# A change to a kernel

A Trainium2 kernel in Tile for eight cores. Each change is traced through the code before it is run; then its result is given, and at the end why.

## The inputs

From the reference program:

~~~python
kernel_name = 'mk_vit_tower_d1_tok_img256_r4_be659f'
~~~

The reference program's inputs, by name, type and shape, before any split over the cores:

~~~text
x: bfloat16 [16, 64, 128, 64]
L0_tok_W: bfloat16 [64, 1152]
L0_attn_Wk: bfloat16 [64, 64]
L0_attn_Wq: bfloat16 [64, 64]
L0_attn_Wv: bfloat16 [64, 64]
L0_attn_Wlr: bfloat16 [64, 1]
L0_attn_blr: bfloat16 [1]
L0_attn_Ws: bfloat16 [2, 64, 64]
L0_attn_bs: bfloat16 [2, 64]
L0_ffn_gate_w: bfloat16 [64, 16]
L0_ffn_gate_b: bfloat16 [16]
L0_ffn_w1: bfloat16 [16, 64, 128]
L0_ffn_w2: bfloat16 [16, 64, 128]
L0_ffn_w3: bfloat16 [16, 128, 64]
~~~

## The kernel

This version passes the check below.

~~~python
import math
import ml_dtypes
import numpy as np
from concourse import mybir
from concourse.kernels.custom_comms.operand import DstId, remote_transfer
from concourse.libnrt import (
    TRN2_NUM_CORES_PER_NODE as NODE,
    PhysicalAddress,
    get_dma_mask_from_physical,
    logical_to_physical_core_id,
)
BF = mybir.dt.bfloat16
F16 = mybir.dt.float16
F32 = mybir.dt.float32
ACT = mybir.ActivationFunctionType
OP = mybir.AluOpType
ENG = mybir.EngineType
LR = 0.001
WD = 0.01
EPS_ADAM = 1e-8
LN_EPS = 1e-5
GSCALE = (2.0 / 64.0) * 0.1 * 0.5
NE = 16
NU = 2 * NE
NSEL = 4
def input_shard_spec():
    return {"x": (("core_a", "core_b", "hbm"), None, None, None)}
def _to_first(node_id_4):
    phys = [logical_to_physical_core_id(lg, node_id_4, trn_type="TRN2") for lg in range(NODE)]
    plan = {}
    for lg, ps in enumerate(phys):
        pd = phys[lg - lg % 8]
        plan[ps] = (lg % 8, pd, get_dma_mask_from_physical(ps, pd), [
            get_dma_mask_from_physical(p, pd) for p in phys[lg - lg % 8 : lg - lg % 8 + 8]
        ])
    return plan
C_ID, C_CEN, C_J, C_DFT, C_TIE, C_END = 0, 128, 256, 384, 400, 416
def _consts():
    c = np.zeros((128, C_END), np.float32)
    c[:, C_ID : C_ID + 128] = np.eye(128)
    blk = np.kron(np.eye(2), np.ones((64, 64))) / 64.0
    c[:, C_CEN : C_CEN + 128] = np.eye(128) - blk
    c[:, C_J : C_J + 128] = blk
    for g in range(2):
        for f in range(9):
            for p in range(16):
                ang = 2.0 * math.pi * f * p / 16.0
                c[64 * g + f, C_DFT + p] = math.cos(ang) / 4.0
                c[64 * g + 9 + f, C_DFT + p] = -math.sin(ang) / 4.0
    c[:, C_TIE : C_TIE + 16] = -np.arange(16) * 2.0**-20
    return c.astype(np.float16)
def _sel():
    c = np.zeros((32, NSEL, 128), np.float32)
    for e in range(NSEL):
        for b in range(2):
            c[16 * b + e, e, 64 * b : 64 * b + 64] = 1.0
    return c.reshape(32, -1).astype(np.float16)
def kernel(tc, ins, outs):
    nc = tc.nc
    out = outs[0]
    x = ins["x"]
    W = ins["L0_tok_W"]
    Ws = ins["L0_attn_Ws"]
    consts_d = nc.inline_tensor(_consts(), name="consts_tab")
    sel_d = nc.inline_tensor(_sel(), name="sel_tab")
    V, S, P, T = nc.vector, nc.scalar, nc.gpsimd, nc.tensor
    H = [slice(0, 512), slice(512, 1024)]
    HALF = [slice(0, 64), slice(64, 128)]
    with (
        tc.sbuf_pool(name="const", bufs=1) as cp,
        tc.sbuf_pool(name="work", bufs=1) as wp,
        tc.sbuf_pool(name="rot", bufs=2) as rp,
        tc.manual_schedule(engines={ENG.PE, ENG.Activation, ENG.DVE, ENG.Pool}),
    ):
        def ct(shape, name, dt=BF):
            return cp.tile(shape, dt, name=name)
        wt = ct([128, 32, 64], "wt")
        cst = ct([128, C_END], "cst", F16)
        S.dma_start(out=cst[:], in_=consts_d[:, :])
        for g in range(2):
            nc.sync.dma_start(
                out=wt[64 * g : 64 * g + 18, :, :],
                in_=W[32 * g : 32 * g + 32, :].rearrange("d (r c) -> r d c", c=64),
            )
        xt = ct([128, 136, 64], "xt")
        xv = x.rearrange("b c t v -> (b c) t v")
        cuts = [0, 40, 72, 104, 128]
        for a, b in zip(cuts[:-1], cuts[1:]):
            nc.sync.dma_start(out=xt[:, a:b, :], in_=xv[:, a:b, :])
        wc = ct([128, 5, 64], "wc")
        wlr = ct([128, 1], "wlr")
        bsc = ct([128, 2], "bsc")
        blr = ct([128, 1], "blr")
        gw = ct([128, 16], "gw")
        gb = ct([128, 16], "gb")
        for b in range(2):
            S.dma_start(out=wc[HALF[b], 0, :], in_=ins["L0_attn_Wk"][:, :])
        S.preload_act_table_set("natural_log_exp_and_others")
        bdw = ct([128, 5, 128], "bdw")
        got = ct([128, 8, 512], "got")
        gotb = [ct([128, 8, 256], f"gotb{b}") for b in range(2)]
        junk = ct([128, 512], "junk")
        V.memset(junk[:].bitcast(mybir.dt.uint32), 0)
        P.memset(bdw[:], 0.0)
        for b in range(2):
            P.dma_start(out=wc[HALF[b], 3:5, :], in_=Ws.rearrange("l d e -> d l e"))
        for b in range(2):
            P.dma_start(out=wlr[HALF[b], :], in_=ins["L0_attn_Wlr"][:, :])
        for b in range(2):
            P.dma_start(out=wc[HALF[b], 2, :], in_=ins["L0_attn_Wv"][:, :])
        for b in range(2):
            P.dma_start(out=wc[HALF[b], 1, :], in_=ins["L0_attn_Wq"][:, :])
        for b in range(2):
            P.dma_start(out=bsc[HALF[b], :], in_=ins["L0_attn_bs"].rearrange("l d -> d l"))
        P.dma_start(
            out=blr[:], in_=ins["L0_attn_blr"].rearrange("(a o) -> a o", a=1).to_broadcast([128, 1])
        )
        for b in range(2):
            P.dma_start(out=gw[HALF[b], :], in_=ins["L0_ffn_gate_w"][:, :])
        P.dma_start(
            out=gb[:],
            in_=ins["L0_ffn_gate_b"].rearrange("(a e) -> a e", a=1).to_broadcast([128, 16]),
        )
        w1t = ct([128, NE, 128], "w1t")
        w2t = ct([128, NE, 128], "w2t")
        w3t = ct([128, NE, 64], "w3t")
        selt = ct([32, NSEL, 128], "selt", F16)
        def late_loads():
            P.dma_start(out=selt[:], in_=sel_d[:, :].rearrange("q (e m) -> q e m", m=128))
            for t, n in ((w1t, "L0_ffn_w1"), (w2t, "L0_ffn_w2")):
                for b in range(2):
                    P.dma_start(out=t[HALF[b], :, :], in_=ins[n].rearrange("e d h -> d e h"))
            P.dma_start(out=w3t[:], in_=ins["L0_ffn_w3"].rearrange("e h o -> h e o"))
        ident = cst[:, C_ID : C_ID + 128]
        cen = cst[:, C_CEN : C_CEN + 128]
        jmat = cst[:, C_J : C_J + 128]
        epsc = ct([128, 1], "epsc", F32)
        V.memset(epsc[:], LN_EPS)
        identb = ct([128, 128], "identb")
        V.tensor_copy(out=identb[:], in_=ident)
        nj = ct([128, 128], "nj")
        V.tensor_scalar_mul(out=nj[:], in0=jmat, scalar1=-1.0)
        i2 = ct([64, 128], "i2")
        V.tensor_copy(out=i2[:, 0:64], in_=ident[0:64, 0:64])
        V.tensor_copy(out=i2[:, 64:128], in_=ident[0:64, 0:64])
        weff = ct([128, 16, 64], "weff", F16)
        WkW1 = ct([128, 128], "WkW1")
        W2T = ct([128, 128], "W2T")
        WkT = ct([128, 128], "WkT")
        h16 = wp.tile([128, 1024], F16, name="h16")
        xn = wp.tile([128, 1024], F16, name="xn")
        q16 = wp.tile([128, 1024], F16, name="q16")
        qlo = wp.tile([128, 1024], F16, name="qlo")
        xq = wp.tile([128, 1024], F16, name="xq")
        s1q = wp.tile([128, 1024], F16, name="s1q")
        s2q = wp.tile([128, 1024], F16, name="s2q")
        hhi = wp.tile([128, 1024], F16, name="hhi")
        hlo = wp.tile([128, 1024], F16, name="hlo")
        xn2 = wp.tile([128, 1024], BF, name="xn2")
        with tc.psum_pool(name="pacc", bufs=1) as pacc:
            acc = [pacc.tile([128, 512], F32, name=f"acc{n}") for n in range(2)]
            with tc.psum_pool(name="pw", bufs=1) as pw:
                wps = [pw.tile([128, 512], F32, name=f"wps{g}") for g in range(2)]
                warm = pw.tile([128, 512], F32, name="warm")
                for _ in range(9):
                    T.matmul(warm[:], lhsT=junk[:, 0:128], rhs=junk[:], start=True, stop=True)
                for g in range(2):
                    for d in range(32):
                        for b in range(2):
                            T.matmul(
                                wps[g][HALF[b], 16 * d : 16 * d + 16],
                                lhsT=wt[64 * g : 64 * g + 18, d, :],
                                rhs=cst[64 * g : 64 * g + 18, C_DFT : C_DFT + 16],
                                start=True,
                                stop=True,
                                tile_position=(64 * g, 64 * b),
                            )
                for _ in range(3):
                    T.matmul(warm[:], lhsT=junk[:, 0:128], rhs=junk[:], start=True, stop=True)
                for g in range(2):
                    src = wps[g][:].rearrange("q (d p) -> q d p", p=16)
                    dst = weff[:, :, 32 * g : 32 * g + 32].rearrange("q p d -> q d p")
                    if g == 0:
                        V.tensor_copy(out=dst, in_=src)
                    else:
                        S.activation(out=dst, in_=src, func=ACT.Copy)
                def stage1(*qs, ps=range(16)):
                    for p in ps:
                        for b in range(2):
                            for q in qs:
                                n, k = divmod(q, 2)
                                o = 1 - b if n == 1 else b
                                t0 = 32 * q + p
                                T.matmul(
                                    acc[n][HALF[o], 256 * k : 256 * k + 256],
                                    lhsT=weff[HALF[b], p, :],
                                    rhs=xt[HALF[b], t0 : t0 + 25 : 8, :],
                                    start=(p == 0 and k == 0),
                                    stop=(p == 15),
                                    tile_position=(64 * b, 64 * o),
                                    skip_group_check=True,
                                )
                stage1(0)
                for b in range(2):
                    P.tensor_copy(out=bdw[HALF[b], :, HALF[b]], in_=wc[HALF[b], :, :])
                Wk, Wq, Wv, W1, W2 = (bdw[:, i, :] for i in range(5))
                wkv = ct([128, 128], "wkv", F16)
                P.tensor_sub(out=wkv[:], in0=Wk, in1=Wv)
                wlr_rep = ct([128, 128], "wlr_rep")
                P.memset(wlr_rep[:], 0.0)
                for b in range(2):
                    P.tensor_copy(
                        out=wlr_rep[HALF[b], HALF[b]], in_=wlr[HALF[b], :].to_broadcast([64, 64])
                    )
                bcol = ct([128, 2], "bcol", F32)
                P.tensor_copy(out=bcol[:], in_=bsc[:])
                hbcol = ct([128, 2], "hbcol", F32)
                P.tensor_scalar_mul(out=hbcol[:], in0=bsc[:], scalar1=0.5)
                hblr = ct([128, 1], "hblr", F32)
                P.tensor_scalar_mul(out=hblr[:], in0=blr[:], scalar1=0.5)
                late_loads()
                nbd = ct([128, 2, 128], "nbd", F16)
                P.memset(nbd[:], 0.0)
                k_tm = wp.tile([128, 8, 2, 65], BF, name="k_tm")
                x1_tm = wp.tile([128, 8, 2, 65], BF, name="x1_tm")
                P.memset(k_tm[:, :, :, 64:65], 1.0)
                P.memset(x1_tm[:, :, :, 64:65], 1.0)
                wdec = ct([128, 2, 65], "wdec", F32)
                P.tensor_scalar_mul(out=wdec[:, :, 0:64], in0=wc[:, 3:5, :], scalar1=1.0 - LR * WD)
                P.tensor_scalar_mul(out=wdec[:, :, 64], in0=bsc[:], scalar1=1.0 - LR * WD)
                bdg = ct([128, 32], "bdg")
                P.memset(bdg[:], 0.0)
                for b in range(2):
                    P.tensor_copy(out=bdg[HALF[b], 16 * b : 16 * b + 16], in_=gw[HALF[b], :])
                for b in range(2):
                    P.memset(gotb[b][:], 0.0)
                gbias = ct([128, 16], "gbias", F32)
                P.tensor_add(out=gbias[:], in0=gb[:], in1=cst[:, C_TIE : C_TIE + 16])
                def spin(t, k):
                    for _ in range(k):
                        T.matmul(t[:], lhsT=junk[:, 0:128], rhs=junk[:], start=True, stop=True)
                def center(n):
                    T.matmul(
                        acc[n][:], lhsT=nj[:], rhs=h16[:, H[n]], start=False, stop=True,
                        skip_group_check=True,
                    )
                    t = rp.tile([128, 512], F16, name="sq")
                    S.activation(out=t[:], in_=acc[n][:], func=ACT.Square)
                    return t
                def rstd(pv):
                    lv = rp.tile([128, 512], F32, name="lv")
                    S.activation(out=lv[:], in_=pv[:], func=ACT.Ln, bias=epsc[:])
                    rs = rp.tile([128, 512], F32, name="rs")
                    S.activation(out=rs[:], in_=lv[:], func=ACT.Exp, scale=-0.5)
                    return rs
                stage1(1, 2)
                V.tensor_copy(
                    out=xt[:, 128:136, :], in_=xt[:, 127:128, :].to_broadcast([128, 8, 64])
                )
                S.activation(out=h16[:, H[0]], in_=acc[0][:], func=ACT.Copy)
                stage1(3, ps=range(8))
                sq0 = center(0)
                stage1(3, ps=range(8, 13))
                pv0 = pw.tile([128, 512], F32, name="pv0")
                T.matmul(pv0[:], lhsT=jmat, rhs=sq0[:], start=True, stop=True)
                rs = rstd(pv0)
                stage1(3, ps=range(13, 16))
                V.tensor_copy(out=h16[:, H[1]], in_=acc[1][:])
                V.tensor_mul(out=xn[:, H[0]], in0=acc[0][:], in1=rs[:])
                tp = pw.tile([128, 2, 128], BF, name="tp", tag="wps1")
                T.transpose(tp[:, 0, :], Wk, identb)
                T.transpose(tp[:, 1, :], W2, identb)
                kk = pw.tile([128, 128], F32, name="kk")
                V.tensor_copy(out=WkT[:], in_=tp[:, 0, :])
                V.tensor_copy(out=W2T[:], in_=tp[:, 1, :])
                warm2 = pw.tile([128, 512], F32, name="warm2", tag="wps0")
                sq1 = center(1)
                spin(warm2, 2)
                T.matmul(kk[:], lhsT=WkT[:], rhs=W1, start=True, stop=True)
                V.tensor_copy(out=WkW1[:], in_=kk[:])
                pv1 = pw.tile([128, 512], F32, name="pv1", tag="pv0")
                T.matmul(pv1[:], lhsT=jmat, rhs=sq1[:], start=True, stop=True)
                spin(warm2, 4)
                rs = rstd(pv1)
                S.preload_act_table_set("silu_and_others")
                V.tensor_mul(out=xn[:, H[1]], in0=acc[1][:], in1=rs[:])
            with tc.psum_pool(name="pp", bufs=6) as pp:
                def mm(name, dt=F32):
                    if dt == BF:
                        return pp.tile([128, 8, 128], BF, name=name, tag="mm")
                    return pp.tile([128, 512], F32, name=name, tag="mm")
                x1 = wp.tile([128, 1024], BF, name="x1")
                gg = wp.tile([128, 1024], BF, name="gg")
                da1 = wp.tile([128, 1024], BF, name="da1")
                da2 = wp.tile([128, 1024], BF, name="da2")
                da1_tm = wp.tile([128, 8, 128], BF, name="da1_tm")
                da2_tm = wp.tile([128, 8, 128], BF, name="da2_tm")
                def two(name):
                    return [rp.tile([128, 512], BF, name=name) for _ in range(2)]
                s1, s2, th, d1, d2 = map(two, ("s1", "s2", "th", "d1", "d2"))
                def f_a1(n):
                    t = mm("a1")
                    T.matmul(t[:], lhsT=WkW1[:], rhs=xn[:, H[n]], start=True, stop=True)
                    return t
                def fwd1(n):
                    a1 = f_a1(n)
                    pk = mm("pk")
                    T.matmul(pk[:], lhsT=Wk, rhs=xn[:, H[n]], start=True, stop=True)
                    S.activation(out=s1[n][:], in_=a1[:], func=ACT.Silu, bias=bcol[:, 0:1])
                    V.tensor_add(out=x1[:, H[n]], in0=pk[:], in1=s1[n][:])
                def alr(n):
                    pl = mm("pl")
                    T.matmul(pl[:], lhsT=wlr_rep[:], rhs=xn[:, H[n]], start=True, stop=True)
                    S.activation(out=th[n][:], in_=pl[:], func=ACT.Tanh, bias=hblr[:], scale=0.5)
                def fwd2(n):
                    a2 = mm("a2")
                    T.matmul(a2[:], lhsT=W2, rhs=x1[:, H[n]], start=True, stop=True)
                    S.activation(out=s2[n][:], in_=a2[:], func=ACT.Silu, bias=bcol[:, 1:2])
                    return a2
                def dsilu(out_, a_, l):
                    S.activation(
                        out=out_[:], in_=a_[:], func=ACT.Derivative_silu, bias=bcol[:, l : l + 1]
                    )
                def ktm(n):
                    kt = mm("kt")
                    for j in range(4):
                        T.matmul(
                            kt[:, 128 * j : 128 * j + 128],
                            lhsT=xn[:, 512 * n + 128 * j : 512 * n + 128 * j + 128],
                            rhs=Wk, start=True, stop=True,
                        )
                    V.tensor_copy(
                        out=k_tm[:, 4 * n : 4 * n + 4, :, 0:64],
                        in_=kt[:].rearrange("q (j b d) -> q j b d", j=4, b=2),
                    )
                def pe_tr(src, n, name):
                    t = mm(name, BF)
                    for j in range(4):
                        T.transpose(
                            t[:, j, :], src[:, 512 * n + 128 * j : 512 * n + 128 * j + 128], identb
                        )
                    return t
                pes = []
                def err_a(n):
                    pe = mm("pe")
                    pes.append(pe)
                    T.matmul(pe[:], lhsT=wkv[:], rhs=xn[:, H[n]], start=True, stop=False)
                    T.matmul(pe[:], lhsT=identb, rhs=s1[n][:], start=False, stop=False)
                def err_b(n):
                    T.matmul(pes[n][:], lhsT=identb, rhs=s2[n][:], start=False, stop=True)
                    V.scalar_tensor_tensor(
                        out=gg[:, H[n]], in0=th[n][:], scalar=1.0, in1=pes[n][:],
                        op0=OP.add, op1=OP.mult,
                    )
                def x1tm(n):
                    t = pe_tr(x1, n, "xtr")
                    V.tensor_copy(
                        out=x1_tm[:, 4 * n : 4 * n + 4, :, 0:64],
                        in_=t[:, 0:4, :].rearrange("q j (b d) -> q j b d", b=2),
                    )
                def back1(n):
                    pd = mm("pd")
                    T.matmul(pd[:], lhsT=identb, rhs=gg[:, H[n]], start=True, stop=False)
                    T.matmul(pd[:], lhsT=W2T[:], rhs=da2[:, H[n]], start=False, stop=True)
                    V.tensor_mul(out=da1[:, H[n]], in0=pd[:], in1=d1[n][:])
                mine = wp.tile([64, 2, 65], BF, name="mine")
                def grad(l, xx, dd):
                    pg = mm("pg")
                    for i in range(16):
                        j, b = divmod(i, 2)
                        T.matmul(
                            pg[0:64, 0:65], lhsT=dd[:, j, HALF[b]], rhs=xx[:, j, b, :],
                            start=(i == 0), stop=(i == 15),
                        )
                    V.tensor_copy(out=mine[:, l, :], in_=pg[0:64, 0:65])
                fwd1(0)
                fwd1(1)
                alr(0)
                err_a(0)
                alr(1)
                a2_0 = fwd2(0)
                ktm(0)
                a2_1 = fwd2(1)
                S.preload_act_table_set("derivative_silu_and_others")
                ktm(1)
                err_a(1)
                err_b(0)
                err_b(1)
                dsilu(d2[0], a2_0, 1)
                dsilu(d2[1], a2_1, 1)
                x1tm(0)
                a1 = f_a1(0)
                dsilu(d1[0], a1, 0)
                V.tensor_mul(out=da2[:, H[0]], in0=gg[:, H[0]], in1=d2[0][:])
                a1 = f_a1(1)
                dsilu(d1[1], a1, 0)
                x1tm(1)
                V.tensor_mul(out=da2[:, H[1]], in0=gg[:, H[1]], in1=d2[1][:])
                def da2tm(n):
                    t = pe_tr(da2, n, "tda")
                    S.activation(
                        out=da2_tm[:, 4 * n : 4 * n + 4, :], in_=t[:, 0:4, :], func=ACT.Copy
                    )
                def da1tm(n):
                    t = pe_tr(da1, n, "tda")
                    V.tensor_copy(out=da1_tm[:, 4 * n : 4 * n + 4, :], in_=t[:, 0:4, :])
                back1(0)
                da2tm(0)
                back1(1)
                da2tm(1)
                da1tm(0)
                da1tm(1)
                grad(1, x1_tm, da2_tm)
                grad(0, k_tm, da1_tm)
                S.preload_act_table_set("silu_and_others")
                every = wp.tile([64, 8, 130], BF, name="every")
                with tc.collective(
                    replica_groups=[list(range(8))], shared_outs=[every[:]], sems=1
                ) as cc:
                    (recv,) = cc.sems
                    inc = cc.remote_dma_broadcast_einops(
                        every[:], mine[:].rearrange("p l c -> p (l c)"), remote_sem=recv,
                        repeat="R p f -> S p R f",
                    )
                    cc.wait_inc(recv, inc, acquire=[every[:]])
                pqs = []
                for n in range(2):
                    pq = mm("pq")
                    pqs.append(pq)
                    T.matmul(pq[:], lhsT=Wq, rhs=xn[:, H[n]], start=True, stop=True)
                    S.activation(out=q16[:, H[n]], in_=pq[:], func=ACT.Copy)
                    V.tensor_sub(out=qlo[:, H[n]], in0=pq[:], in1=q16[:, H[n]])
                def spinm(k):
                    t = mm("warm")
                    spin(t, k)
                spinm(2)
                nb = wp.tile([128, 2], F32, name="nb")
                for l in range(2):
                    pgs = mm("pgs")
                    for r in range(8):
                        for b in range(2):
                            T.matmul(
                                pgs[HALF[b], 0:64],
                                lhsT=every[:, r, 65 * l : 65 * l + 64],
                                rhs=identb[0:64, 0:64],
                                start=(r == 0), stop=(r == 7),
                            )
                    for r in range(8):
                        T.matmul(
                            pgs[:, 64:65], lhsT=i2[:], rhs=every[:, r, 65 * l + 64 : 65 * l + 65],
                            start=(r == 0), stop=(r == 7),
                        )
                    gab = rp.tile([128, 65], F32, name="gab")
                    S.activation(out=gab[:], in_=pgs[:, 0:65], func=ACT.Abs)
                    V.tensor_scalar_add(out=gab[:], in0=gab[:], scalar1=EPS_ADAM / GSCALE)
                    V.reciprocal(out=gab[:], in_=gab[:])
                    gs = rp.tile([128, 65], F32, name="gs")
                    V.tensor_mul(out=gs[:], in0=pgs[:, 0:65], in1=gab[:])
                    for b in range(2):
                        s_ = HALF[b]
                        V.scalar_tensor_tensor(
                            out=nbd[s_, l, s_], in0=gs[s_, 0:64], scalar=-LR,
                            in1=wdec[s_, l, 0:64], op0=OP.mult, op1=OP.add,
                        )
                    V.scalar_tensor_tensor(
                        out=nb[:, l : l + 1], in0=gs[:, 64:65], scalar=-LR,
                        in1=wdec[:, l, 64:65], op0=OP.mult, op1=OP.add,
                    )
                def r1(n):
                    a1 = mm("qa1")
                    T.matmul(a1[:], lhsT=nbd[:, 0, :], rhs=q16[:, H[n]], start=True, stop=True)
                    S.activation(out=s1q[:, H[n]], in_=a1[:], func=ACT.Silu, bias=nb[:, 0:1])
                    V.tensor_add(out=xq[:, H[n]], in0=q16[:, H[n]], in1=s1q[:, H[n]])
                def r2(n):
                    a2 = mm("qa2")
                    T.matmul(a2[:], lhsT=nbd[:, 1, :], rhs=xq[:, H[n]], start=True, stop=True)
                    S.activation(out=s2q[:, H[n]], in_=a2[:], func=ACT.Silu, bias=nb[:, 1:2])
                for t in (q16, qlo):
                    for n in range(2):
                        T.matmul(
                            acc[n][:], lhsT=cen, rhs=t[:, H[n]], start=False, stop=True,
                            skip_group_check=True,
                        )
                r1(0)
                r1(1)
                spinm(2)
                r2(0)
                r2(1)
                for t in (s1q, s2q):
                    for n in range(2):
                        T.matmul(
                            acc[n][:], lhsT=cen, rhs=t[:, H[n]], start=False, stop=True,
                            skip_group_check=True,
                        )
                S.preload_act_table_set("natural_log_exp_and_others")
                sqs = []
                for n in (1, 0):
                    if n == 1:
                        V.tensor_copy(out=hhi[:, H[0]], in_=acc[0][:])
                        V.tensor_sub(out=hlo[:, H[0]], in0=acc[0][:], in1=hhi[:, H[0]])
                    sq2 = rp.tile([128, 512], F16, name="sq")
                    sqs.insert(0, sq2)
                    S.activation(out=sq2[:], in_=acc[n][:], func=ACT.Square)
                V.tensor_copy(out=hhi[:, H[1]], in_=acc[1][:])
            with tc.psum_pool(name="pm", bufs=3) as pm:
                def pair(name):
                    return pm.tile([128, 2, 512], F32, name=name, tag="pair")
                dispb = [cp.tile([128, NE, 512], BF, name=f"dispb{n}") for n in range(2)]
                sls, xss, hids = {}, {}, {}
                def m_sel(e0):
                    db = pair("db")
                    for e in (e0, e0 + 1):
                        T.matmul(
                            db[:, e - e0, :], lhsT=selt[:, e, :], rhs=dT[:, H[0]],
                            start=True, stop=True,
                        )
                    for e in (e0, e0 + 1):
                        xs = rp.tile([128, 512], BF, name="xs", bufs=6)
                        V.tensor_mul(out=xs[:], in0=xn2[:, H[0]], in1=db[:, e - e0, :])
                        xss[e] = xs
                def pieces(u):
                    e = u % NE
                    if u < NU - 4:
                        return [(o, o, e, lambda a: a) for o in range(2)]
                    o, k = divmod(u - (NU - 4), 2)
                    perm = lambda a: a.rearrange("q (jj j v) -> q j jj v", jj=2, j=4)
                    return [(i, o, NE - 4 + 2 * k + i, perm) for i in range(2)]
                def m_h1(u):
                    c, e = divmod(u, NE)
                    t = pair("h1")
                    for i, o, e, perm in pieces(u):
                        T.matmul(
                            t[:, i, :], lhsT=w1t[HALF[o], e, :], rhs=perm(xn2[HALF[o], H[c]]),
                            start=True, stop=True,
                        )
                    sl = rp.tile([128, 2, 512], BF, name="sl", bufs=6)
                    S.activation(out=sl[:], in_=t[:], func=ACT.Silu)
                    sls[u] = sl
                def m_xs(u):
                    c, e = divmod(u, NE)
                    xs = rp.tile([128, 512], BF, name="xs", bufs=6)
                    P.tensor_mul(out=xs[:], in0=xn2[:, H[c]], in1=dispb[c][:, e, :])
                    xss[u] = xs
                def m_h2(u):
                    c, e = divmod(u, NE)
                    t = pair("h2")
                    for i, o, e, perm in pieces(u):
                        T.matmul(
                            t[:, i, :], lhsT=w2t[HALF[o], e, :],
                            rhs=perm(xss[NE * c + e][HALF[o], :]), start=True, stop=True,
                        )
                    hid = rp.tile([128, 2, 512], BF, name="hid", bufs=6)
                    V.tensor_mul(out=hid[:], in0=t[:], in1=sls[u][:])
                    hids[u] = hid
                def m_w3(u):
                    c, e = divmod(u, NE)
                    for b in range(2):
                        T.matmul(
                            y[c][HALF[b], :], lhsT=w3t[:, e, :], rhs=hids[u][:, b, :],
                            start=False, stop=(e == NE - 1), skip_group_check=True,
                        )
                def m_res1(c, i):
                    T.matmul(
                        y[c][:], lhsT=ident, rhs=(h16, q16, s1q, s2q)[i][:, H[c]],
                        start=(i == 0), stop=False, skip_group_check=True,
                    )
                def m_res(c):
                    for i in range(4):
                        m_res1(c, i)
                ov = out.rearrange("(r b) (v h jj j) d -> h jj b v r (j d)", b=2, v=64, h=2, jj=2)
                def fin_a(c):
                    yb = rp.tile([128, 512], F16, name="yb")
                    S.activation(
                        out=yb[:].rearrange("q (j jj v) -> q jj j v", j=4, jj=2),
                        in_=y[c][:].rearrange("q (jj j v) -> q jj j v", jj=2, j=4), func=ACT.Copy,
                    )
                    return yb
                def fin_b(yb):
                    pz = pacc.tile([128, 4, 128], F32, name="pz0", tag="acc0")
                    for j in range(4):
                        T.matmul(
                            pz[:, j, :], lhsT=yb[:, 128 * j : 128 * j + 128], rhs=ident,
                            start=True, stop=True,
                        )
                    return pz
                def fin_c(pz):
                    yt = wp.tile([128, 2, 4, 64], BF, name="yt0")
                    V.tensor_copy(out=yt[:], in_=pz[:].rearrange("q j (b d) -> q b j d", b=2))
                    with tc.collective(
                        replica_groups=[list(range(8))], shared_outs=[got[:]], sems=1
                    ) as cc:
                        (recv,) = cc.sems
                        inc = cc.remote_dma_broadcast_einops(
                            got[:], yt[:].rearrange("q b j d -> q (b j d)"), remote_sem=recv,
                            repeat="R p f -> S p R f",
                        )
                        cc.wait_inc(recv, inc, acquire=[got[:]])
                    for jj in range(2):
                        for b in range(2):
                            nc.sync.dma_start(
                                out=ov[0, jj, b],
                                in_=got[HALF[jj], :, 256 * b : 256 * b + 256],
                            )
                yo, yl = [], []
                def tok_a(yb):
                    for o in range(2):
                        t = pacc.tile([128, 512], F32, name=f"yo{o}", tag=f"acc{o}")
                        yo.append(t)
                        for j in range(4):
                            T.matmul(
                                t[:, 64 * j : 64 * j + 64],
                                lhsT=yb[:, 128 * j : 128 * j + 128], rhs=ident[:, HALF[o]],
                                start=(j == 0), stop=False, skip_group_check=True,
                            )
                def tok_w3(u):
                    for i, o, e, _ in pieces(u):
                        for j in range(4):
                            T.matmul(
                                yo[o][:, 64 * j : 64 * j + 64],
                                lhsT=hids[u][:, i, 128 * j : 128 * j + 128], rhs=w3t[:, e, :],
                                start=False, stop=(e == NE - 1), skip_group_check=True,
                            )
                def tok_y(o):
                    t = wp.tile([128, 256], BF, name=f"yl{o}")
                    yl.append(t)
                    if o == 0:
                        S.activation(out=t[:], in_=yo[o][:, 0:256], func=ACT.Copy)
                    else:
                        V.tensor_copy(out=t[:], in_=yo[o][:, 0:256])
                def send():
                    same = _to_first(0) == _to_first(1)
                    with tc.collective(
                        replica_groups=[list(range(8))], shared_outs=[g[:] for g in gotb], sems=2
                    ) as cc:
                        for arm in tc.SwitchCoreId([ENG.Pool], n=NODE if same else 4 * NODE):
                            rank, pd, mask, masks = _to_first(arm.node_id_4 & 1)[arm.pa.phys]
                            pa = PhysicalAddress.from_phys(pd)
                            for o in range(2):
                                cc.remote_dma_fused([
                                    remote_transfer(
                                        dst_ids=[DstId(rid=pa.rid, pnc=pa.pnc)],
                                        dma_engine_mask=mask, remote_sem=cc.sems[o].sem,
                                        src=yl[o][:], dst=gotb[o][:, rank, :],
                                    )
                                ])
                                if rank == 0:
                                    cc.wait_inc(
                                        cc.sems[o], sum(bin(m).count("1") for m in masks),
                                        acquire=[gotb[o][:]],
                                    )
                    for o in range(2):
                        for jj, q in enumerate((nc.sync, S)):
                            q.dma_start(out=ov[1, jj, 1 - o], in_=gotb[o][HALF[jj], :, :])
                pv = pair("pv")
                lg = pair("lg")
                wrm = pair("wrm")
                def junkmm(t, k):
                    for _ in range(k):
                        T.matmul(t, lhsT=junk[:, 0:128], rhs=junk[:], start=True, stop=True)
                for n in (1, 0):
                    for j in range(4):
                        k = 4 * n + j
                        T.matmul(
                            lg[:, 1, 2 * k : 2 * k + 2],
                            lhsT=sqs[n][:, 128 * j : 128 * j + 128],
                            rhs=cst[:, C_J : C_J + 128 : 64], start=True, stop=True,
                        )
                    T.matmul(pv[:, n, :], lhsT=jmat, rhs=sqs[n][:], start=True, stop=True)
                def g_log(n):
                    for k in range(4 * n, 4 * n + 4):
                        for i, t in enumerate((hhi, hlo)):
                            T.matmul(
                                wrm[:, n, 32 * k : 32 * k + 32],
                                lhsT=t[:, 128 * k : 128 * k + 128],
                                rhs=bdg[:], start=(i == 0), stop=(i == 1),
                            )
                g_log(0)
                def gt(name, k, dt=F32):
                    return [wp.tile([128, 8, k], dt, name=f"{name}{n}") for n in range(2)]
                L, top, msk, disp = gt("L", 16), gt("top", 8), gt("msk", 16, BF), gt("disp", 16, BF)
                z = wp.tile([128, 8, 17], F32, name="z")
                ez = wp.tile([128, 8, 18], BF, name="ez")
                rd = wp.tile([128, 8, 1], F32, name="rd")
                dm, th2, w2nd = (wp.tile([128, 8, 1], F32, name=k) for k in ("dm", "th2", "w2nd"))
                msk1 = wp.tile([128, 8, 16], BF, name="mtop")
                lt = wp.tile([128, 16], F32, name="lt")
                rt = wp.tile([128, 16], F32, name="rt")
                S.activation(out=lt[:], in_=lg[:, 1, 0:16], func=ACT.Ln, bias=epsc[:])
                S.activation(out=rt[:], in_=lt[:], func=ACT.Exp, scale=-0.5)
                lv2 = wp.tile([128, 2, 512], F32, name="lv2")
                rs2 = wp.tile([128, 2, 512], F32, name="rs2")
                S.activation(out=lv2[:], in_=pv[:], func=ACT.Ln, bias=epsc[:])
                S.activation(out=rs2[:], in_=lv2[:], func=ACT.Exp, scale=-0.5)
                bc = lambda t: t.to_broadcast([128, 8, 16])
                def g_evac(n):
                    V.tensor_tensor(
                        out=L[n][:],
                        in0=wrm[:, n, 128 * n : 128 * n + 128].rearrange("q (g e) -> q g e", e=16),
                        in1=bc(rt[:, 8 * n : 8 * n + 8].unsqueeze(2)), op=OP.mult,
                    )
                    V.tensor_tensor(
                        out=L[n][:], in0=L[n][:], in1=bc(gbias[:].unsqueeze(1)), op=OP.add
                    )
                def g_max(n):
                    for g in range(8):
                        V.max(out=top[n][:, g, :], in_=L[n][:, g, :])
                def g_exp0():
                    V.tensor_tensor(
                        out=z[:, :, 0:16], in0=L[0][:], in1=bc(top[0][:, :, 0:1]), op=OP.subtract
                    )
                    V.tensor_sub(out=z[:, :, 16], in0=top[0][:, :, 1], in1=top[0][:, :, 0])
                    S.activation(out=ez[:, :, 0:17], in_=z[:], func=ACT.Exp)
                    V.tensor_tensor(
                        out=msk[0][:], in0=L[0][:], in1=bc(top[0][:, :, 1:2]), op=OP.is_ge
                    )
                def g_disp0():
                    V.tensor_scalar_add(out=rd[:], in0=ez[:, :, 16:17], scalar1=1.0)
                    V.reciprocal(out=rd[:], in_=rd[:])
                    V.tensor_mul(out=msk[0][:], in0=msk[0][:], in1=ez[:, :, 0:16])
                    V.tensor_mul(out=disp[0][:], in0=msk[0][:], in1=bc(rd[:]))
                def g_msk1():
                    V.tensor_sub(out=dm[:], in0=top[1][:, :, 0:1], in1=top[1][:, :, 1:2])
                    V.tensor_tensor(
                        out=msk[1][:], in0=L[1][:], in1=bc(top[1][:, :, 1:2]), op=OP.is_ge
                    )
                    V.tensor_tensor(
                        out=msk1[:], in0=L[1][:], in1=bc(top[1][:, :, 0:1]), op=OP.is_ge
                    )
                def g_tanh1():
                    S.activation(out=th2[:], in_=dm[:], func=ACT.Tanh, scale=0.5)
                def g_disp1():
                    V.tensor_scalar(
                        out=w2nd[:], in0=th2[:], scalar1=-0.5, scalar2=0.5, op0=OP.mult, op1=OP.add
                    )
                    V.tensor_mul(out=msk[1][:], in0=msk[1][:], in1=bc(w2nd[:]))
                    V.tensor_mul(out=msk1[:], in0=msk1[:], in1=bc(th2[:]))
                    V.tensor_add(out=disp[1][:], in0=msk[1][:], in1=msk1[:])
                def pdt_view(t):
                    return t.bitcast(BF).rearrange("q (k t) -> q k t", k=8)
                pdt = [pdt_view(pair("pdt")[:, 0, :]), None]
                dT = wp.tile([32, 1024], BF, name="dT")
                dT_d = nc.dram_tensor("dT_scratch", [32, 1024], BF)
                def g_tr(n):
                    for k in range(4):
                        T.transpose(
                            pdt[n][0:32, k, :],
                            disp[n][:, 2 * k : 2 * k + 2, :].rearrange("q b e -> q (b e)"), identb,
                        )
                def g_dma(n):
                    V.tensor_copy(
                        out=dT[:, H[n]],
                        in_=pdt[n][0:32, 0:4, :].rearrange("q k t -> q (k t)"),
                    )
                    nc.sync.dma_start(out=dT_d[:, H[n]], in_=dT[:, H[n]])
                    cut = [NSEL, 8, 12, 16] if n == 0 else [0, 4, 8, 12, 16]
                    for e0, e1 in zip(cut[:-1], cut[1:]):
                        for b in range(2):
                            nc.sync.dma_start(
                                out=dispb[n][HALF[b], e0:e1, :],
                                in_=dT_d[16 * b + e0 : 16 * b + e1, H[n]]
                                .unsqueeze(0)
                                .to_broadcast([64, e1 - e0, 512]),
                            )
                def g_xn(n):
                    V.tensor_mul(out=xn2[:, H[n]], in0=acc[n][:], in1=rs2[:, n, :])
                g_evac(0)
                g_max(0)
                g_exp0()
                S.preload_act_table_set("silu_and_others")
                V.tensor_sub(out=hlo[:, H[1]], in0=acc[1][:], in1=hhi[:, H[1]])
                g_disp0()
                junkmm(lg[:, 0, :], 7)
                g_log(1)
                junkmm(lg[:, 0, :], 3)
                g_tr(0)
                g_xn(0)
                m_h1(0)
                g_dma(0)
                m_h1(1)
                g_evac(1)
                m_sel(0)
                y = [pacc.tile([128, 512], F32, name="y0", tag="acc0"), None]
                m_res(0)
                def keep_warm(k):
                    for _ in range(k):
                        T.matmul(
                            y[0][:], lhsT=junk[:, 0:128], rhs=junk[:], start=False, stop=False,
                            skip_group_check=True,
                        )
                keep_warm(2)
                g_max(1)
                g_msk1()
                m_h2(0)
                m_h1(2)
                keep_warm(2)
                m_sel(2)
                m_h2(1)
                keep_warm(2)
                for u in range(NU):
                    if NSEL <= u + 4 < NU:
                        m_xs(u + 4)
                    if 3 <= u + 2 < NU:
                        m_h1(u + 2)
                    if u == 1:
                        g_tanh1()
                    if 2 <= u + 1 < NU:
                        m_h2(u + 1)
                    if u == 2:
                        g_xn(1)
                        g_disp1()
                    if u == 4:
                        pdt[1] = pdt_view(
                            pacc.tile([128, 512], F32, name="pdt1", tag="acc1")[:]
                        )
                        g_tr(1)
                    if u == 5:
                        g_dma(1)
                    if u == 7:
                        y[1] = pacc.tile([128, 512], F32, name="y1", tag="acc1")
                    if 7 <= u < 11:
                        m_res1(1, u - 7)
                    if u == NU - 2:
                        tok_a(yb1)
                    if u - 2 >= NU - 4:
                        tok_w3(u - 2)
                    elif u >= 2:
                        m_w3(u - 2)
                    if u - 2 == NU - 5:
                        yb1 = fin_a(1)
                    if u == NE + 1:
                        yb0 = fin_a(0)
                    if u == NE + 2:
                        pz0 = fin_b(yb0)
                    if u == NE + 3:
                        fin_c(pz0)
                tok_y(0)
                tok_w3(NU - 2)
                tok_w3(NU - 1)
                tok_y(1)
                send()
~~~

## The check

Each version is built for the chip and then run in the instruction-level simulator with its race detector on. The run must end, and the outputs must be finite and agree with the reference within bounds. A version can fail by a data race, a semaphore race, a deadlock, NaN or inf, wrong values, a read of memory that it has not written, or a refusal by the build. The simulator fills memory that was never written with NaN and refuses most reads of bytes that still belong to an earlier tile. Tile gives a tile its slot at its first write; tiles of one tag take their slots in the order in which the code first writes them, while other ready work may be reordered; a deadlock over slots is found when the kernel is built.

## Change 1, to the kernel above

~~~diff
--- before.py
+++ after.py
@@ -23,6 +23,7 @@
 NE = 16
 NU = 2 * NE
 NSEL = 4
+NTOK = NU - 5
 def input_shard_spec():
     return {"x": (("core_a", "core_b", "hbm"), None, None, None)}
 def _to_first(node_id_4):
@@ -515,16 +516,23 @@
                             start=True, stop=True,
                         )
                     for e in (e0, e0 + 1):
-                        xs = rp.tile([128, 512], BF, name="xs", bufs=6)
+                        xs = rp.tile([128, 512], BF, name="xs", bufs=8)
                         V.tensor_mul(out=xs[:], in0=xn2[:, H[0]], in1=db[:, e - e0, :])
                         xss[e] = xs
                 def pieces(u):
-                    e = u % NE
-                    if u < NU - 4:
-                        return [(o, o, e, lambda a: a) for o in range(2)]
-                    o, k = divmod(u - (NU - 4), 2)
-                    perm = lambda a: a.rearrange("q (jj j v) -> q j jj v", jj=2, j=4)
-                    return [(i, o, NE - 4 + 2 * k + i, perm) for i in range(2)]
+                    c, v = divmod(u, NE)
+                    if c == 0:
+                        pe = [(0, v), (1, v)]
+                    elif v == 0:
+                        pe = [(0, 0), (0, 1)]
+                    elif v == NE - 1:
+                        pe = [(1, NE - 2), (1, NE - 1)]
+                    else:
+                        pe = [(0, v + 1), (1, v - 1)]
+                    perm = lambda a: a
+                    if u >= NTOK:
+                        perm = lambda a: a.rearrange("q (jj j v) -> q j jj v", jj=2, j=4)
+                    return [(i, o, e, perm) for i, (o, e) in enumerate(pe)]
                 def m_h1(u):
                     c, e = divmod(u, NE)
                     t = pair("h1")
@@ -538,7 +546,7 @@
                     sls[u] = sl
                 def m_xs(u):
                     c, e = divmod(u, NE)
-                    xs = rp.tile([128, 512], BF, name="xs", bufs=6)
+                    xs = rp.tile([128, 512], BF, name="xs", bufs=8)
                     P.tensor_mul(out=xs[:], in0=xn2[:, H[c]], in1=dispb[c][:, e, :])
                     xss[u] = xs
                 def m_h2(u):
@@ -553,10 +561,10 @@
                     V.tensor_mul(out=hid[:], in0=t[:], in1=sls[u][:])
                     hids[u] = hid
                 def m_w3(u):
-                    c, e = divmod(u, NE)
-                    for b in range(2):
-                        T.matmul(
-                            y[c][HALF[b], :], lhsT=w3t[:, e, :], rhs=hids[u][:, b, :],
+                    c = u // NE
+                    for i, o, e, _ in pieces(u):
+                        T.matmul(
+                            y[c][HALF[o], :], lhsT=w3t[:, e, :], rhs=hids[u][:, i, :],
                             start=False, stop=(e == NE - 1), skip_group_check=True,
                         )
                 def m_res1(c, i):
@@ -796,9 +804,10 @@
                 m_sel(2)
                 m_h2(1)
                 keep_warm(2)
+                m_xs(NSEL)
                 for u in range(NU):
-                    if NSEL <= u + 4 < NU:
-                        m_xs(u + 4)
+                    if NSEL <= u + 5 < NU:
+                        m_xs(u + 5)
                     if 3 <= u + 2 < NU:
                         m_h1(u + 2)
                     if u == 1:
@@ -819,13 +828,13 @@
                         y[1] = pacc.tile([128, 512], F32, name="y1", tag="acc1")
                     if 7 <= u < 11:
                         m_res1(1, u - 7)
-                    if u == NU - 2:
+                    if u == NTOK + 2:
                         tok_a(yb1)
-                    if u - 2 >= NU - 4:
+                    if u - 2 >= NTOK:
                         tok_w3(u - 2)
                     elif u >= 2:
                         m_w3(u - 2)
-                    if u - 2 == NU - 5:
+                    if u - 2 == NTOK - 1:
                         yb1 = fin_a(1)
                     if u == NE + 1:
                         yb0 = fin_a(0)
@@ -833,8 +842,8 @@
                         pz0 = fin_b(yb0)
                     if u == NE + 3:
                         fin_c(pz0)
+                tok_w3(NU - 2)
                 tok_y(0)
-                tok_w3(NU - 2)
                 tok_w3(NU - 1)
                 tok_y(1)
                 send()
~~~

### Trace

1. Hunks in order.
- `NTOK = NU - 5` = 27.
- `xs` bufs go from 6 to 8 in `m_sel` and `m_xs` (pool `rot`, 1 KiB per slot per partition).
- `pieces(u)` gets a new (o, e) table, with `perm` for u >= 27.
- `m_w3` takes its pieces from that table and writes `y[c][HALF[o], :]`.
- `m_xs(NSEL)` comes before the loop, and `m_xs(u + 5)` replaces `m_xs(u + 4)`.
- `tok_a`, `tok_w3` and `fin_a(1)` thresholds now use `NTOK`.
- `tok_w3(NU - 2)` moves ahead of `tok_y(0)`.

2. Does the table cover every (half, expert) once? For c = 0 it is [(0,v),(1,v)], as before. For c = 1, half 0 gets e = 0, 1 at v=0, then v+1 for v=1..14, which is 2..15. Half 1 gets v-1 = 0..13, then 14, 15 at v=15. Each half has sixteen experts, none twice. `perm` is fixed before the final list is built, so each returned tuple holds the intended lambda.

3. Do all consumers agree on the table? `m_h1` puts piece i in `t[:, i, :]` with `w1t[HALF[o], e, :]` and `xn2[HALF[o], H[c]]`. `m_h2` uses the same i, o, e with `xss[NE * c + e][HALF[o], :]`. `hid` multiplies matching tiles, and `m_w3` takes `hids[u][:, i, :]` with `w3t[:, e, :]` into `HALF[o]`. At u=16 both pieces have o=0 and accumulate one after the other into y[1] partitions 0..63; at u=31 both have o=1. Both operands of each K=64 matmul sit on the same half, and outputs i=0 and i=1 are separate banks of the two-bank pair. The values are consistent.

4. Is each `xs` written before its read? `m_h2(u+1)` runs at trip u. With c = 1 it needs index u+2 (half 0) and u (half 1).
- u=0: `m_xs(5)`. Indices 0..3 came from `m_sel` and 4 from the call before the loop, so `m_h2(2)`, at u=1, finds `xss[2]`.
- u=15: `m_xs(20)`, then `m_h2(16)` reads `xss[16]` and `xss[17]`, made at u=11 and u=12.
- u=29: `m_h2(30)` reads 31 (made at u=26) and 29.
- u=30: `m_h2(31)` reads 30 and 31.
The condition `u + 5 < NU` stops at u=26, writing 31. Every index from 4 to 31 is made once.

5. Can rotation over 8 slots deadlock or overwrite a live tile? Index k reuses the slot of k-8. The latest reader of index j in c = 1 is `m_h2(j+1)`, at trip j. `m_xs(k)` is issued at trip k-5, and the old tile's last reader at or before trip k-8. For k=24 that is trip 19 against trip 16: `xss[16]` is last read by `m_h2(17)` at trip 16. For k=31, slot of 23: trip 26 against trip 23. The Pool wait is always on TensorE work already behind it in the code, and that work needs only earlier `xs` tiles. No cycle closes.

6. Are the sources of the moved Pool reads ready? `m_xs(4)` reads `xn2[:, H[0]]`, from `g_xn(0)`, and `dispb[0][:, 4, :]`, whose DMA is in `g_dma(0)` with cuts [4, 8, 12, 16]; both are issued before it. `m_xs(16)` now falls at u=11; `g_dma(1)` is at u=5 and `g_xn(1)` at u=2. Tile orders these reads after the writes. Pool touches only SBUF here.

7. `sl` and `hid` keep 6 slots: are they enough with the earlier token switch? hid(u+1) at trip u reuses hid(u-5), read by its w3 step at trip u-3. sl(u+2) at trip u reuses sl(u-4), read at trip u-5. Both are released earlier.

8. Tail of chunk 1, by trips.
- u=28: `m_w3(26)`, pieces (0,11) and (1,9), is the last write to y[1]. Then `u - 2 == NTOK - 1` fires `fin_a(1)` and binds `yb1`.
- u=29: `tok_a(yb1)`, then `tok_w3(27)`.
- u=30: `tok_w3(28)`.
- u=31: `tok_w3(29)`.
- After: 30, then 31.
So `yb1` exists before use, and no u is both in y and in yo, nor missed. Units 27..31 use `perm`, giving column order (j, jj, v); `fin_a` writes `yb` as (j jj v) too, so the token slices `128 * j` match.

9. Slots of `pacc`: yo[0] takes acc0 after `pz0`, whose reader `fin_c` was at u=19. yo[1] takes acc1 after y[1], whose reader is `fin_a(1)`, already issued on ScalarE. `tok_a` uses `start=(j == 0)`; as the Trainium skill's PSUM page states, that clears the bits of the bank, so j=1..3 overwrite their clear columns and later `start=False` writes add. Each yo has its own bank, so its clear cannot hurt the other.

10. Is yo[0] complete when `tok_y(0)` reads it? `tok_w3(30)` is v=14: (0,15) and (1,13). `tok_w3(31)` is v=15: (1,14) and (1,15), only yo[1]. The new order puts `tok_w3(NU - 2)` ahead of `tok_y(0)`, so half 0 is full. With the old order expert 15 would have been lost; the move closes that. The ScalarE read of acc0 then overlaps TensorE writes to acc1, a different bank, so there is no collision. `stop=(e == NE - 1)` fires at u=30 for yo[0] and at u=31 for yo[1]. y[1] had no stop in the earlier version either, since its w3 experts ended at 11; flag 0x2 acts like 0x0 in any case, and `skip_group_check=True` stands on those writes.

11. Pool's neighbours: `fin_c` opens its collective at u=19, now after `m_xs(24)`. The `yt` it sends comes from VectorE, whose earlier work at that trip is the product of `m_h2(20)`, needing `xss[20]` and `xss[21]`, both older. Later `m_xs` calls wait only on older readers. `send()` keeps its place and its semaphore counts.

12. Space: `xs` grows by 2 x 1024 B. Summing the large tiles gives about 91 KB for `const`, 55 KB for `work` and 56 KB for `rot`, near 203,000 B against about 212,800 B. The margin is around 9 KB. PSUM remains 2 + 6 banks.

13. Weighing: no fault was found. The riskiest new access is the skewed read of `xss[u+2]` by `m_h2(u+1)`, covered by `m_xs(u + 5)` and `bufs=8`; the other is the early drain of yo[0], covered by the moved `tok_w3(NU - 2)`. One more expert step is added in fp32 after the fp16 `yb1` rounding, which does not threaten the bounds. The forecast is a pass.

Verdict before the run: it passes the check (chance of passing: 91 in 100).

### Result

The version passed the check.

## Why change 1 passed

A near version read memory that it had not written, or went out of bounds:

~~~text
concourse.bass_interp.WorkerFailure: Worker process crashed during simulation: 2 (exit code 1), 7 (exit code 1)
Worker 2 raised RuntimeError: Attempt to read data for sbuf tensor xn2_171 (id: 41) accessed memory that's uninitialized
(The other workers' errors are in this exception's `raised`, and on stderr.)
~~~

From that version to this one:

~~~diff
--- before.py
+++ after.py
@@ -780,5 +780,4 @@
                 junkmm(lg[:, 0, :], 7)
                 g_log(1)
-                m_xs(NSEL)
                 junkmm(lg[:, 0, :], 3)
                 g_tr(0)
@@ -806,4 +805,5 @@
                 m_h2(1)
                 keep_warm(2)
+                m_xs(NSEL)
                 for u in range(NU):
                     if NSEL <= u + 5 < NU:
~~~

The call that could most easily have broken is the new `m_xs(NSEL)`. It runs `P.tensor_mul(out=xs[:], in0=xn2[:, H[c]], in1=dispb[c][:, e, :])` with c = 0 and e = 4. `xn2[:, H[0]]` has one writer, `g_xn(0)`. `dispb[0][:, 4, :]` comes from the DMAs of `g_dma(0)`, whose first cut is 4 to 8. In the passing version the call stands after `m_h2(1)` and `keep_warm(2)`, so both writers are already traced, and Tile, which tracks dependencies through each tile's access history, makes the Pool read wait for them.

The near version put the call after `g_log(1)`, ahead of `g_tr(0)`, `g_xn(0)` and `g_dma(0)`. No write stood before it in the code, so there was nothing to wait for. The message reports an uninitialized read of `xn2`. It names no instruction, but the moved call is the reader: it is the only line that differs, and every other read of `xn2` stands after the `g_xn` call that writes it. `dispb[0]` was equally unwritten there, though the message does not mention it.

The deciding rule comes from the code's order and from Tile's tracking: a read gains a wait only for writes already traced. The remaining risks close as well: eight `xs` slots cover the skewed reads, and `tok_w3(NU - 2)` now precedes `tok_y(0)`.

On a chip. No chip run of this version is shown, and a pass in the simulator leaves that open.

The trace in hindsight. The forecast was right. Step 6 decided it: the sources of `m_xs(4)` are `g_xn(0)` and `g_dma(0)`, "both are issued before it". Step 13 then named the skewed `xss` read and the yo[0] drain as riskiest, and not this placement, which the near version shows was the sensitive one.

Step 11 is false in "needing `xss[20]` and `xss[21]`". Unit 20 has v = 4, so `pieces` gives (0, 5) and (1, 3), that is `xss[21]` and `xss[19]`. They are made at u=16 and u=14, so its conclusion stands. Step 5's rule that the latest reader of index j is `m_h2(j+1)` fails for j = 31, whose latest reader is `m_h2(31)` at trip 30; no later tile takes that slot, so nothing turns on it.

The pass settles the slot rotation in step 5, the space in step 12 and, for the simulator, the rounding doubt in step 13.

To carry over. When a prefetch call is hoisted out of a loop under Tile, list every operand it reads and check that each writer stands earlier in the code, since a read traced before its writer gets no wait for it.
